# Attention stage: mean-square chain, score-maximum buffer and key-copy engine reworked

A Trainium2 kernel in raw Bass, reviewed for correctness before it was run.

## The reference

~~~python
import numpy as np
import jax
import jax.numpy as jnp
def _softmax(x, axis=-1):
    return jax.nn.softmax(x, axis=axis)
def _gelu(x):
    return jax.nn.gelu(x, approximate=True)
def _silu(x):
    return jax.nn.silu(x)
def _sigmoid(x):
    return jax.nn.sigmoid(x)
def _layernorm(x, axis=-1, eps=1e-05):
    m = jnp.mean(x, axis=axis, keepdims=True)
    v = jnp.var(x, axis=axis, keepdims=True)
    return (x - m) / jnp.sqrt(v + eps)
def _scatter_add(tgt, idx, src, axis=0):
    return tgt.at[idx].add(src)
def _segment_sum(src, seg, n):
    return jax.ops.segment_sum(src, seg, n)
kernel_name = 'mk_decoder_postln_d1_seqx_r8_f45a67'
def setup_inputs(seed: int=0):
    np.random.seed(seed)
    _w = jnp.asarray
    def _rec_inputs():
        import jax
        import jax.numpy as jnp
        _rk = jax.random.key(seed)
        x = -0.0002928 + 1 * jax.random.normal(jax.random.fold_in(_rk, 1), (64, 64, 128), jnp.float32)
        _lenS = 64 - jax.random.randint(jax.random.fold_in(_rk, 7), (64,), 0, max(1, 64 // 4) + 1, jnp.int32)
        _lenS2 = 64 - jax.random.randint(jax.random.fold_in(_rk, 8), (64,), 0, max(1, 64 // 4) + 1, jnp.int32)
        _ctx_1024P = jax.random.normal(jax.random.fold_in(_rk, 11), (64, 16, 128), jnp.float32)
        _ctx_1024c = jax.random.dirichlet(jax.random.fold_in(_rk, 511), 0.3 * jnp.ones((16,), jnp.float32), (64, 64))
        _ctx_1024t = jnp.einsum('bsk,bkd->bsd', _ctx_1024c, _ctx_1024P)
        _ctx_1024t = _ctx_1024t * jax.lax.rsqrt(jnp.mean(jnp.square(_ctx_1024t)) + 1e-12) * 0.953939
        ctx_1024 = -1.39393e-06 + 0.999914 * (_ctx_1024t + 0.3 * jax.random.normal(jax.random.fold_in(_rk, 611), (64, 64, 128), jnp.float32))
        return (x, ctx_1024)
    x, ctx_1024 = _rec_inputs()
    def _L0_attn_setup():
        import jax, jax.numpy as jnp
        import numpy as np
        H, D, CR, SEL_K = (8, 64, 32, 16)
        ROPE_DIM, THETA, WINDOW, GROUPS = (32, 10000.0, 64, 2)
        INTER, HID, QC = (64, 128, 32)
        NEG = -1e+30
        def _rope_cache(t):
            half = ROPE_DIM // 2
            inv = 1.0 / THETA ** (jnp.arange(half, dtype=jnp.float32) * 2.0 / ROPE_DIM)
            ang = jnp.arange(t, dtype=jnp.float32)[:, None] * inv[None, :]
            return (jnp.cos(ang), jnp.sin(ang))
        def _apply_partial_rope(x, cos, sin):
            half = ROPE_DIM // 2
            x1, x2, rest = (x[..., :half], x[..., half:ROPE_DIM], x[..., ROPE_DIM:])
            return jnp.concatenate([x1 * cos - x2 * sin, x1 * sin + x2 * cos, rest], -1)
        def _rmsnorm(x, g, eps=1e-06):
            return x * jax.lax.rsqrt(jnp.mean(x * x, -1, keepdims=True) + eps) * g
        key = jax.random.key(seed)
        ks = jax.random.split(key, 9)
        f = lambda k, shp, s: jax.random.normal(k, shp, jnp.float32) * s
        return {'h': f(ks[0], (1, 256, HID), 1.0), 'w_qc': f(ks[1], (HID, QC), QC ** (-0.5)), 'w_qup': f(ks[2], (QC, H * D), (H * D) ** (-0.5)), 'w_k': f(ks[3], (HID, D), HID ** (-0.5)), 'w_v': f(ks[4], (HID, D), HID ** (-0.5)), 'g_qnorm': jnp.ones((D,), jnp.float32), 'g_knorm': jnp.ones((D,), jnp.float32), 'w_gate': f(ks[5], (D, 3), 0.05), 'b_gate': jnp.zeros((3,), jnp.float32), 'sink_logit': f(ks[6], (H,), 0.1), 'w_out_group': f(ks[7], (GROUPS, H // GROUPS * D, INTER), 0.05), 'w_out': f(ks[8], (GROUPS * INTER, HID), 0.03)}
    _L0_attn_all = _L0_attn_setup()
    _L0_attn_in = {k: v for k, v in _L0_attn_all.items() if k in ('w_qc', 'w_qup', 'w_k', 'w_v', 'g_qnorm', 'g_knorm', 'w_gate', 'b_gate', 'sink_logit', 'w_out_group', 'w_out')}
    del _L0_attn_all
    def _L0_xattn_setup():
        import jax, jax.numpy as jnp
        import numpy as np
        H = 16
        D_MODEL = 128
        D_K = D_MODEL // H
        def _split_heads(x, B, S):
            return x.reshape(B, S, H, D_K).transpose(0, 2, 1, 3)
        key = jax.random.key(seed)
        ks = jax.random.split(key, 11)
        B, S, D = (2, 256, D_MODEL)
        sc = 1.0 / np.sqrt(D)
        return {'query': jax.random.normal(ks[0], (B, S, D), jnp.float32), 'key': jax.random.normal(ks[1], (B, S, D), jnp.float32), 'value': jax.random.normal(ks[2], (B, S, D), jnp.float32), 'Wq': jax.random.normal(ks[3], (D, D), jnp.float32) * sc, 'bq': jnp.zeros((D,), jnp.float32), 'Wk': jax.random.normal(ks[4], (D, D), jnp.float32) * sc, 'bk': jnp.zeros((D,), jnp.float32), 'Wv': jax.random.normal(ks[5], (D, D), jnp.float32) * sc, 'bv': jnp.zeros((D,), jnp.float32), 'Wo': jax.random.normal(ks[6], (D, D), jnp.float32) * sc, 'bo': jnp.zeros((D,), jnp.float32)}
    _L0_xattn_all = _L0_xattn_setup()
    _L0_xattn_in = {k: v for k, v in _L0_xattn_all.items() if k in ('Wq', 'bq', 'Wk', 'bk', 'Wv', 'bv', 'Wo', 'bo')}
    del _L0_xattn_all
    def _L0_ffn_setup():
        import jax, jax.numpy as jnp
        import numpy as np
        B, S, D = (1, 256, 128)
        I = 256
        E = 8
        K = 2
        LIMIT = 7.0
        ALPHA = 1.702
        EPS = 1e-05
        def _swiglu(h):
            x_glu = jnp.minimum(h[..., ::2], LIMIT)
            x_lin = jnp.clip(h[..., 1::2], -LIMIT, LIMIT)
            return x_glu * jax.nn.sigmoid(ALPHA * x_glu) * (x_lin + 1.0)
        def _moe(t, gate_w, gate_b, mlp1_w, mlp1_b, mlp2_w, mlp2_b):
            T = t.shape[0]
            logits = t @ gate_w + gate_b
            top_v, top_i = jax.lax.top_k(logits, K)
            probs = jax.nn.softmax(top_v, axis=-1)
            w = jnp.zeros((T, E), t.dtype).at[jnp.arange(T)[:, None], top_i].set(probs)
            def body(acc, ew):
                w1, b1, w2, b2, we = ew
                h = _swiglu(t @ w1 + b1)
                y = h @ w2 + b2
                return (acc + we[:, None] * y, None)
            acc0 = jnp.zeros((T, t.shape[1]), t.dtype)
            acc, _ = jax.lax.scan(body, acc0, (mlp1_w, mlp1_b, mlp2_w, mlp2_b, w.T))
            return acc
        key = jax.random.key(seed)
        ks = jax.random.split(key, 4)
        s = 0.02
        return {'x': jax.random.normal(ks[0], (B, S, D), jnp.float32), 'norm_scale': jnp.ones((D,), jnp.float32), 'gate_w': jax.random.normal(ks[1], (D, E), jnp.float32) * s, 'gate_b': jnp.zeros((E,), jnp.float32), 'mlp1_w': jax.random.normal(ks[2], (E, D, 2 * I), jnp.float32) * s, 'mlp1_b': jnp.zeros((E, 2 * I), jnp.float32), 'mlp2_w': jax.random.normal(ks[3], (E, I, D), jnp.float32) * s, 'mlp2_b': jnp.zeros((E, D), jnp.float32)}
    _L0_ffn_all = _L0_ffn_setup()
    _L0_ffn_in = {k: v for k, v in _L0_ffn_all.items() if k in ('norm_scale', 'gate_w', 'gate_b', 'mlp1_w', 'mlp1_b', 'mlp2_w', 'mlp2_b')}
    del _L0_ffn_all
    return {'x': x, 'ctx_1024': ctx_1024, 'L0_attn_w_qc': _L0_attn_in['w_qc'], 'L0_attn_w_qup': _L0_attn_in['w_qup'], 'L0_attn_w_k': _L0_attn_in['w_k'], 'L0_attn_w_v': _L0_attn_in['w_v'], 'L0_attn_g_qnorm': _L0_attn_in['g_qnorm'], 'L0_attn_g_knorm': _L0_attn_in['g_knorm'], 'L0_attn_w_gate': _L0_attn_in['w_gate'], 'L0_attn_b_gate': _L0_attn_in['b_gate'], 'L0_attn_sink_logit': _L0_attn_in['sink_logit'], 'L0_attn_w_out_group': _L0_attn_in['w_out_group'], 'L0_attn_w_out': _L0_attn_in['w_out'], 'L0_xattn_Wq': _L0_xattn_in['Wq'], 'L0_xattn_bq': _L0_xattn_in['bq'], 'L0_xattn_Wk': _L0_xattn_in['Wk'], 'L0_xattn_bk': _L0_xattn_in['bk'], 'L0_xattn_Wv': _L0_xattn_in['Wv'], 'L0_xattn_bv': _L0_xattn_in['bv'], 'L0_xattn_Wo': _L0_xattn_in['Wo'], 'L0_xattn_bo': _L0_xattn_in['bo'], 'L0_ffn_norm_scale': _L0_ffn_in['norm_scale'], 'L0_ffn_gate_w': _L0_ffn_in['gate_w'], 'L0_ffn_gate_b': _L0_ffn_in['gate_b'], 'L0_ffn_mlp1_w': _L0_ffn_in['mlp1_w'], 'L0_ffn_mlp1_b': _L0_ffn_in['mlp1_b'], 'L0_ffn_mlp2_w': _L0_ffn_in['mlp2_w'], 'L0_ffn_mlp2_b': _L0_ffn_in['mlp2_b']}
def reference(x, ctx_1024, L0_attn_w_qc, L0_attn_w_qup, L0_attn_w_k, L0_attn_w_v, L0_attn_g_qnorm, L0_attn_g_knorm, L0_attn_w_gate, L0_attn_b_gate, L0_attn_sink_logit, L0_attn_w_out_group, L0_attn_w_out, L0_xattn_Wq, L0_xattn_bq, L0_xattn_Wk, L0_xattn_bk, L0_xattn_Wv, L0_xattn_bv, L0_xattn_Wo, L0_xattn_bo, L0_ffn_norm_scale, L0_ffn_gate_w, L0_ffn_gate_b, L0_ffn_mlp1_w, L0_ffn_mlp1_b, L0_ffn_mlp2_w, L0_ffn_mlp2_b):
    import jax
    import jax.numpy as jnp
    def _L0_attn_ref(h, w_qc, w_qup, w_k, w_v, g_qnorm, g_knorm, w_gate, b_gate, sink_logit, w_out_group, w_out):
        import jax, jax.numpy as jnp
        import numpy as np
        H, D, CR, SEL_K = (8, 64, 32, 16)
        ROPE_DIM, THETA, WINDOW, GROUPS = (32, 10000.0, 64, 2)
        INTER, HID, QC = (64, 128, 32)
        NEG = -1e+30
        def _rope_cache(t):
            half = ROPE_DIM // 2
            inv = 1.0 / THETA ** (jnp.arange(half, dtype=jnp.float32) * 2.0 / ROPE_DIM)
            ang = jnp.arange(t, dtype=jnp.float32)[:, None] * inv[None, :]
            return (jnp.cos(ang), jnp.sin(ang))
        def _apply_partial_rope(x, cos, sin):
            half = ROPE_DIM // 2
            x1, x2, rest = (x[..., :half], x[..., half:ROPE_DIM], x[..., ROPE_DIM:])
            return jnp.concatenate([x1 * cos - x2 * sin, x1 * sin + x2 * cos, rest], -1)
        def _rmsnorm(x, g, eps=1e-06):
            return x * jax.lax.rsqrt(jnp.mean(x * x, -1, keepdims=True) + eps) * g
        b, t, _ = h.shape
        cos, sin = _rope_cache(t)
        q = (h @ w_qc @ w_qup).reshape(b, t, H, D).transpose(0, 2, 1, 3)
        q = _rmsnorm(_apply_partial_rope(q, cos, sin), g_qnorm)
        k = _rmsnorm(_apply_partial_rope(h @ w_k, cos, sin), g_knorm)
        v = h @ w_v
        scale = 1.0 / np.sqrt(D).astype(np.float32)
        qpos = jnp.arange(t)
        sink = jnp.broadcast_to(sink_logit[None, :, None, None], (b, H, t, 1))
        nb = t // CR
        kc = k[:, :nb * CR].reshape(b, nb, CR, D).mean(2)
        vc = v[:, :nb * CR].reshape(b, nb, CR, D).mean(2)
        comp_valid = ((jnp.arange(nb) + 1) * CR - 1)[None, :] <= qpos[:, None]
        any_blk = comp_valid.any(-1, keepdims=True)
        safe = jnp.where(any_blk, comp_valid, True)
        sc_raw = jnp.einsum('bhqd,bnd->bhqn', q, kc) * scale
        pc = jax.nn.softmax(jnp.concatenate([jnp.where(safe, sc_raw, NEG), sink], -1), -1)
        comp_out = jnp.einsum('bhqn,bnd->bhqd', pc[..., :nb], vc)
        comp_out = jnp.where(any_blk[None, None], comp_out, 0.0)
        sel_sc = jnp.where(comp_valid, sc_raw, -jnp.inf)
        top_idx = jax.lax.top_k(sel_sc, min(SEL_K, nb))[1]
        sel_blocks = (top_idx[..., :, None] == jnp.arange(nb)).any(-2)
        block_of = jnp.minimum(qpos // CR, nb - 1)
        causal = qpos[:, None] >= qpos[None, :]
        in_range = qpos < nb * CR
        tok_sel = sel_blocks[..., block_of] & (causal & in_range[None, :])[None, None]
        scores_full = jnp.einsum('bhqd,bkd->bhqk', q, k) * scale
        ps = jax.nn.softmax(jnp.where(tok_sel, scores_full, NEG), -1)
        sel_out = jnp.einsum('bhqk,bkd->bhqd', ps, v)
        sw = causal & (qpos[:, None] - qpos[None, :] < WINDOW)
        pw = jax.nn.softmax(jnp.concatenate([jnp.where(sw[None, None], scores_full, NEG), sink], -1), -1)
        sw_out = jnp.einsum('bhqk,bkd->bhqd', pw[..., :t], v)
        g = jax.nn.sigmoid(q @ w_gate + b_gate)
        g = g / jnp.clip(g.sum(-1, keepdims=True), 1e-06)
        mixed = g[..., 0:1] * comp_out + g[..., 1:2] * sel_out + g[..., 2:3] * sw_out
        x = mixed.transpose(0, 2, 1, 3).reshape(b, t, GROUPS, H // GROUPS * D)
        y = jnp.einsum('btgf,gfi->btgi', x, w_out_group).reshape(b, t, GROUPS * INTER)
        return y @ w_out
    def _L0_xattn_ref(query, key, value, Wq, bq, Wk, bk, Wv, bv, Wo, bo):
        import jax, jax.numpy as jnp
        import numpy as np
        H = 16
        D_MODEL = 128
        D_K = D_MODEL // H
        def _split_heads(x, B, S):
            return x.reshape(B, S, H, D_K).transpose(0, 2, 1, 3)
        B, S, D = query.shape
        q = _split_heads(query @ Wq + bq, B, S)
        k = _split_heads(key @ Wk + bk, B, key.shape[1])
        v = _split_heads(value @ Wv + bv, B, value.shape[1])
        scores = jnp.einsum('bhqd,bhkd->bhqk', q, k) / jnp.sqrt(jnp.asarray(D_K, q.dtype))
        p_attn = jax.nn.softmax(scores, axis=-1)
        x = jnp.einsum('bhqk,bhkd->bhqd', p_attn, v)
        x = x.transpose(0, 2, 1, 3).reshape(B, S, H * D_K)
        return x @ Wo + bo
    def _L0_ffn_ref(x, norm_scale, gate_w, gate_b, mlp1_w, mlp1_b, mlp2_w, mlp2_b):
        import jax, jax.numpy as jnp
        import numpy as np
        B, S, D = (1, 256, 128)
        I = 256
        E = 8
        K = 2
        LIMIT = 7.0
        ALPHA = 1.702
        EPS = 1e-05
        def _swiglu(h):
            x_glu = jnp.minimum(h[..., ::2], LIMIT)
            x_lin = jnp.clip(h[..., 1::2], -LIMIT, LIMIT)
            return x_glu * jax.nn.sigmoid(ALPHA * x_glu) * (x_lin + 1.0)
        def _moe(t, gate_w, gate_b, mlp1_w, mlp1_b, mlp2_w, mlp2_b):
            T = t.shape[0]
            logits = t @ gate_w + gate_b
            top_v, top_i = jax.lax.top_k(logits, K)
            probs = jax.nn.softmax(top_v, axis=-1)
            w = jnp.zeros((T, E), t.dtype).at[jnp.arange(T)[:, None], top_i].set(probs)
            def body(acc, ew):
                w1, b1, w2, b2, we = ew
                h = _swiglu(t @ w1 + b1)
                y = h @ w2 + b2
                return (acc + we[:, None] * y, None)
            acc0 = jnp.zeros((T, t.shape[1]), t.dtype)
            acc, _ = jax.lax.scan(body, acc0, (mlp1_w, mlp1_b, mlp2_w, mlp2_b, w.T))
            return acc
        Bx, Sx, Dx = x.shape
        ms = jnp.mean(x * x, axis=-1, keepdims=True)
        t = (x * jax.lax.rsqrt(ms + EPS) * norm_scale).reshape(Bx * Sx, Dx)
        y = _moe(t, gate_w, gate_b, mlp1_w, mlp1_b, mlp2_w, mlp2_b)
        return x + y.reshape(Bx, Sx, Dx)
    x = _layernorm(x + _L0_attn_ref(x, L0_attn_w_qc, L0_attn_w_qup, L0_attn_w_k, L0_attn_w_v, L0_attn_g_qnorm, L0_attn_g_knorm, L0_attn_w_gate, L0_attn_b_gate, L0_attn_sink_logit, L0_attn_w_out_group, L0_attn_w_out), axis=-1)
    x = _layernorm(x + _L0_xattn_ref(x, ctx_1024, ctx_1024, L0_xattn_Wq, L0_xattn_bq, L0_xattn_Wk, L0_xattn_bk, L0_xattn_Wv, L0_xattn_bv, L0_xattn_Wo, L0_xattn_bo), axis=-1)
    x = _layernorm(x + _L0_ffn_ref(x, L0_ffn_norm_scale, L0_ffn_gate_w, L0_ffn_gate_b, L0_ffn_mlp1_w, L0_ffn_mlp1_b, L0_ffn_mlp2_w, L0_ffn_mlp2_b), axis=-1)
    return x
_drawn_inputs = setup_inputs
def setup_inputs(seed=0):
    import zlib
    import numpy as np
    out = dict(_drawn_inputs(seed))
    spreads = {'L0_attn_g_qnorm': (1.0, 0.6),
     'L0_attn_g_knorm': (1.0, 0.6),
     'L0_attn_b_gate': (0.0, 2.0),
     'L0_xattn_bq': (0.0, 0.32),
     'L0_xattn_bk': (0.0, 2.0),
     'L0_xattn_bv': (0.0, 0.1),
     'L0_xattn_bo': (0.0, 0.1),
     'L0_ffn_norm_scale': (1.0, 0.6),
     'L0_ffn_gate_b': (0.0, 0.281),
     'L0_ffn_mlp1_b': (0.0, 0.8),
     'L0_ffn_mlp2_b': (0.0, 0.272)}
    factors = {'L0_attn_w_gate': 8.0,
     'L0_attn_sink_logit': 8.0,
     'L0_ffn_mlp1_w': 4.006,
     'L0_ffn_mlp2_w': 3.597}
    for name, (base, spread) in spreads.items():
        noise = np.random.default_rng([zlib.crc32(name.encode()), seed]).standard_normal(out[name].shape)
        drawn = base * np.exp(spread * noise) if base else spread * noise
        out[name] = jnp.asarray(drawn.astype(out[name].dtype))
    for name, factor in factors.items():
        out[name] = (out[name] * factor).astype(out[name].dtype)
    return out
~~~

## The kernel before

This version passed the check below.

Parts that the change does not touch are left out, as marked.

~~~python
import math
import numpy as np
import concourse.bass as bass
from concourse import mybir
from concourse.alu_op_type import AluOpType as ALU
from contextlib import ExitStack
F32 = mybir.dt.float32
BF16 = mybir.dt.bfloat16
F32R = mybir.dt.float32r
U32 = mybir.dt.uint32
I32 = mybir.dt.int32
HIGH = 0xFFFFF000
ACT = mybir.ActivationFunctionType
AX = mybir.AxisListType
P = 128
T = 64
NEG = -1.0e30
CAP = 4096
TRASH = 2 * CAP
ROW = P + 2
SPLIT = 20
PARTS = ((0, SPLIT), (SPLIT, CAP // P - SPLIT))
PART_PAIRS = tuple(n + 4 for t, n in PARTS)
PAIRS = sum(PART_PAIRS)
LISTS = (0, 8 * P * SPLIT + P)
DISP = 8 * CAP + 2 * P
# ... lines 27 to 38 left out
class Tile:
    def __init__(self, at, lag):
# ... lines 41 to 44 left out
        self.live = not self.static or 0 <= self.t < tiles
        self.u2, self.u4 = self.c % 2, self.c % 4
    def wait(self, eng, sem, per=1):
        eng.wait_ge(sem, (self.t + 1) * per)
# ... lines 49 to 60 left out
TABLES = {"table": 2 * 64 + 2 * 64 + 1 + 3 + 3 + 8 + 32 + 32 + 4 * 69 + P, "table64": 512 + 2 * P, "table32": P + 512}
# ... lines 62 to 64 left out
def attention(nc, x, xT, table, table64, table32, v_dram, x1, tiles, later, disp):
    H, D, W = 8, 64, 69
    GW = 4 * W
    LAG, U = 9, 4
    with ExitStack() as ctx:
        def sb(name, shape, dt=F32):
            return ctx.enter_context(nc.sbuf_tensor("a_" + name, shape, dt))
        def sem(name):
            return ctx.enter_context(nc.semaphore("a_" + name))
        tab = sb("tab", [P, 512 + TABLES["table"]])
        tab64 = sb("tab64", [D, TABLES["table64"]])
        tab32 = sb("tab32", [32, TABLES["table32"]])
        wqkv = tab[:, 0:640]
        gq, gk, gqc, wgate, bg, snk, cos, sin, maskf, idf = columns(
            tab[:, 640:], D, D, 1, 3, 3, H, 32, 32, GW, P)
        wogT, wout = (v.rearrange("p (g f) -> p g f", g=2) for v in columns(tab64[:, :], 512, 2 * P))
        wqcT, wqup = columns(tab32[:, :], P, H * D)
        wc = sb("wc", [P, 4, P])
        gg = sb("gg", [P, 2, D])
        wg = sb("wg", [P, 3])
        maskb = sb("maskb", [P, GW], BF16)
        idb = sb("idb", [P, P], BF16)
        halfneg = sb("halfneg", [P, 16])
        xTt = sb("xTt", [P, 2, P])
        xt = sb("xt", [P, 2, P])
        qk = sb("qk", [P, 4, 10, D])
        sq = sb("sq", [P, 2, 9, D])
        ta = sb("ta", [P, 9, 32])
        tb = sb("tb", [P, 9, 32])
        ss = sb("ss", [P, 9])
        ms = sb("ms", [P, 2, 10])
        rinv = sb("rinv", [P, 4, 10])
        kd = sb("kd", [P, 2, 2, D])
        VB = sb("VB", [P, 4, 2, P])
        qT = sb("qT", [P, 2, 4, P])
        KB = sb("KB", [P, 2, 2, W])
        mx = sb("mx", [P, H])
        s5 = sb("s5", [P, 2, H, 5])
        gl = sb("gl", [P, H, 3])
        nbg = sb("nbg", [P, 3])
        nb = sb("nb", [P, 2, H])
        u3 = sb("u3", [P, H, 3])
        mc = sb("mc", [P, H])
        arg = sb("arg", [P, 2, H, 7])
        ex = sb("ex", [P, 2, H, 7])
        den = sb("den", [P, 2, H, 3])
        dg = sb("dg", [P, H, 3])
        rdg = sb("rdg", [P, H, 3])
        dd = sb("dd", [P, H, 3])
        gs = sb("gs", [P, H])
        wt = sb("wt", [P, H, 3])
        pa = sb("pa", [P, 2, H])
        pc = sb("pc", [P, 2, H, 2])
        E = sb("E", [P, 4, H, D])
        Pm = sb("Pm", [P, 2, H, D])
        PT = sb("PT", [P, 4, P])
        mT = sb("mT", [P, 4, P])
        r = sb("r", [P, 2, P])
        st = sb("st", [P, 6])
        mv = sb("mv", [P, 2, 2])
        ve = sb("ve", [P, 1])
        rs = sb("rs", [P, 2])
        xo = sb("xo", [P, 2, P])
        ps = ctx.enter_context(nc.psum_tensor("a_ps", [P, 8, 512], F32))
        flat = ps[:, 0:2, :].rearrange("p a b -> p (a b)")
        ps_qk = flat[:, 0:9 * D].rearrange("p (h d) -> p h d", d=D)
        ps_qkv = flat[:, 0:10 * D].rearrange("p (h d) -> p h d", d=D)
        ps_y = ps[:, 1, 256:256 + P]
        ps_qT, ps_kT = ps[:, 2, :], ps[:, 3, 0:P]
        ps_S = ps[:, 4:6, 0:GW]
        ps_Sh = ps_S.rearrange("p a (h w) -> p a h w", w=W)
        ps_PT, ps_mT = ps[:, 6, :], ps[:, 7, :]
        loaded, factors_in = sem("loaded"), sem("factors_in")
        made = sem("made")
        prods, weights_kept = sem("prods"), sem("weights_kept")
        xT_in, x_in, stored = ([sem(f"{k}{i}") for i in range(2)] for k in ("xT_in", "x_in", "stored"))
        v_spread, v_kept = ([sem(f"{k}{i}") for i in range(4)] for k in ("v_spread", "v_kept"))
        sined, scores_kept, gate_args = sem("sined"), sem("scores_kept"), sem("gate_args")
        projected, kqv_copied, squared = sem("projected"), sem("kqv_copied"), sem("squared")
        roped, mean_sq, inv_rms, k_normed = sem("roped"), sem("mean_sq"), sem("inv_rms"), sem("k_normed")
        turned, qT_copied, kT_copied, k_means = sem("turned"), sem("qT_copied"), sem("kT_copied"), sem("k_means")
        scored, maxed, exped, args, small_exp = sem("scored"), sem("maxed"), sem("exped"), sem("args"), sem("small_exp")
        mixing, mixed, P_turned, PT_copied = sem("mixing"), sem("mixed"), sem("P_turned"), sem("PT_copied")
        summed, mT_copied, y_done, y_added = sem("summed"), sem("mT_copied"), sem("y_done"), sem("y_added")
        ln_var, ln_rstd, x1_done = sem("ln_var"), sem("ln_rstd"), sem("x1_done")
        dve_n, pool_n = sem("dve_n"), sem("pool_n")
        NLOAD = 2
        def rstd(t):
            if t + 7 < tiles:
                return rinv[:, (t + 7) % 4, 9:10], inv_rms, t + 8
            return rs[:, t % 2:t % 2 + 1], ln_rstd, t + 8 - tiles
        block = ctx.enter_context(nc.Block())
        @block.sync
        def _(sp):
# ... lines 159 to 163 left out
            def slot(at):
# ... lines 165 to 181 left out
                if b.live:
                    b.wait(sp, kqv_copied)
                    sp.dma_start(v_dram[bass.ds(b.t * P, P), :], qk[:, b.u4, 9, :]).then_inc(b.ring(v_kept), 16)
                e = Tile(at, 5)
                if e.live:
                    e.wait_ring(sp, v_kept, 16)
                    e.free(sp, summed, 4)
                    for q in range(2):
                        for h in range(2):
                            sp.dma_start(VB[D * h:D * h + D, e.u4, q, D * h:D * h + D],
                                         v_dram[bass.ds(e.t * P + D * q, D), :]).then_inc(e.ring(v_spread), 16)
                f = Tile(at, 7)
# ... lines 194 to 204 left out
        def _(pe):
# ... lines 206 to 215 left out
            def slot(at):
# ... lines 217 to 225 left out
                if e.live:
# ... lines 227 to 234 left out
                    for c in range(4):
                        for g in range(2):
                            for q in range(2):
                                last = nc.tensor.matmul(
                                    ps_Sh[D * q:D * q + D, g, c, :],
                                    qT[D * g:D * g + D, e.u2, c, D * q:D * q + D],
                                    KB[D * g:D * g + D, e.u2, q, :],
                                    start=False, stop=True, skip_group_check=True)
                    last.then_inc(scored, 1)
                if d.live:
                    d.wait(pe, roped)
                    d.wait(pe, k_normed)
                    d.free(pe, qT_copied, 1)
                    d.free(pe, kT_copied, 1)
                    for c in range(4):
                        nc.tensor.transpose(ps_qT[:, c * P:(c + 1) * P],
                                            qk[:, d.u4, 2 * c:2 * c + 2, :].rearrange("p h d -> p (h d)"), idf[:, :])
                    nc.tensor.transpose(ps_kT, kd[:, d.u2, :, :].rearrange("p h d -> p (h d)"),
                                        idf[:, :]).then_inc(turned, 1)
                if k.live:
                    k.wait(pe, mT_copied)
                    k.free(pe, y_added, 1)
                    before = Tile(at, 1)
                    if before.live:
                        before.wait(pe, squared)
                    for c in range(4):
                        last = nc.tensor.matmul(ps_y, mT[:, c, :], wc[:, c, :], start=(c == 0), stop=(c == 3))
                    last.then_inc(y_done, 1)
                if a.live:
                    a.wait_ring(pe, xT_in, 16)
                    a.free(pe, squared, 1)
                    if k.live:
                        k.wait(pe, y_added)
# ... lines 268 to 272 left out
                if h.live:
# ... lines 274 to 278 left out
                    for q in range(2):
                        last = nc.tensor.matmul(
                            ps_mT.rearrange("p (c t) -> p c t", c=4)[:, :, D * q:D * q + D],
                            VB[:, h.u4, q, :], PT[:, :, D * q:D * q + D], start=True, stop=True)
                    last.then_inc(summed, 1)
            unrolled(slot, tiles, LAG, U)
        @block.scalar
        def _(act):
            act.wait_ge(prods, 1)
            nc.scalar.activation(wqkv[:, 0:512], ps_qT, ACT.Copy).then_inc(weights_kept, 1)
            def slot(at):
                a, d, e, h = (Tile(at, n) for n in (0, 3, 4, 7))
                if h.live:
                    h.wait(act, P_turned)
                    h.free(act, summed, 1)
                    nc.scalar.activation(PT[:, :, :].rearrange("p c t -> p (c t)"), ps_PT,
                                         ACT.Copy).then_inc(PT_copied, 1)
                if d.live:
                    d.wait(act, turned)
                    d.free(act, scored, 2)
                    nc.scalar.activation(qT[:, d.u2, :, :].rearrange("p c t -> p (c t)"), ps_qT,
                                         ACT.Copy).then_inc(qT_copied, 1)
                    nc.scalar.activation(KB[:, d.u2, :, 0:D], ps_kT.rearrange("p (b k) -> p b k", b=2),
                                         ACT.Copy).then_inc(kT_copied, 1)
                if e.live:
                    e.wait(act, maxed)
                    e.free(act, mixed, 4)
                    e.free(act, mixing, 2)
                    for g in range(H):
                        last = nc.scalar.activation(E[:, e.u4, g, :], ps_Sh[:, g % 2, g // 2, 0:D], ACT.Exp,
                                                    bias=nb[:, e.u2, g:g + 1], scale=rinv[:, e.u4, g:g + 1],
                                                    accum_out=den[:, e.u2, g, 1:2])
                    last.then_inc(exped, 1)
                    e.wait(act, args)
                    e.wait(act, gate_args)
                    nc.scalar.activation(ex[:, e.u2, :, :], arg[:, e.u2, :, :], ACT.Exp).then_inc(small_exp, 1)
                if a.live:
                    a.wait(act, projected)
                    a.free(act, turned, 4)
                    a.wait_ring(act, v_kept, 16, back=4)
                    nc.scalar.activation(qk[:, a.u4, :, :], ps_qkv, ACT.Copy).then_inc(kqv_copied, 1)
                    a.free(act, mean_sq, 2)
                    nc.scalar.activation(sq[:, a.u2, :, :], ps_qk, ACT.Square).then_inc(squared, 1)
                    if a.t == 0:
                        act.wait_ge(prods, 2)
                        nc.scalar.activation(wc[:, :, :].rearrange("p c n -> p (c n)"), ps_mT,
                                             ACT.Copy).then_inc(weights_kept, 1)
                if h.live:
                    h.wait(act, summed)
                    h.free(act, y_done, 1)
                    nc.scalar.activation(mT[:, :, :].rearrange("p c t -> p (c t)"), ps_mT,
                                         ACT.Copy).then_inc(mT_copied, 1)
            unrolled(slot, tiles, LAG, U)
        @block.gpsimd
        def _(pool):
            n = Count(pool, pool_n)
            G = nc.gpsimd
            n.add(G.memset(halfneg[:, :], -0.5))
            G.memset(later.blank, 0.0).then_inc(later.pattern_made, 1)
            pool.wait_ge(later.pattern_made, 1)
            G.iota(later.pattern.rearrange("p (j d) -> p j d", d=ROW)[:, :, P:P + 1].bitcast(I32), [[1, later.FILL], [1, 1]],
                   base=TRASH, channel_multiplier=later.FILL).then_inc(later.pattern_made, 1)
            G.memset(later.VB[:, :, :, :, :], 0.0).then_inc(later.cleared, 1)
            G.memset(later.ones[:, :], 1.0).then_inc(later.cleared, 1)
# ... lines 343 to 352 left out
            def slot(at):
                b, e, f, k = (Tile(at, n) for n in (1, 4, 6, 8))
                if f.live:
                    f.wait(pool, mixing)
                    f.free(pool, P_turned, 2)
                    c = n.add(G.tensor_tensor(
                        Pm[:, f.u2, :, :], E[:, f.u4, :, :],
                        pa[:, f.u2, :].unsqueeze(2).to_broadcast([P, H, D]), ALU.mult))
                    n.upto(c)
# ... lines 362 to 365 left out
                if b.live:
                    b.wait(pool, kqv_copied)
                    b.free(pool, roped, 1)
                    q = qk[:, b.u4, 0:9, :]
                    G.tensor_tensor(tb[:, :, :].rearrange("p h (w k) -> p h w k", w=2),
                                    q[:, :, 0:32].rearrange("p h (w k) -> p h w k", w=2)[:, :, ::-1, :],
                                    sin[:, :].rearrange("p (w k) -> p w k", w=2).unsqueeze(1).to_broadcast([P, 9, 2, 16]),
                                    ALU.mult).then_inc(sined, 1)
                if e.live:
                    e.wait(pool, scores_kept)
                    e.free(pool, small_exp, 2)
                    c = n.add(G.tensor_tensor(gl[:, :, :], s5[:, e.u2, :, 2:5],
                                              rinv[:, e.u4, 0:H].unsqueeze(2).to_broadcast([P, H, 3]), ALU.mult))
                    n.upto(c)
                    G.tensor_tensor(arg[:, e.u2, :, 4:7], nbg[:, :].unsqueeze(1).to_broadcast([P, H, 3]),
                                    gl[:, :, :], ALU.subtract).then_inc(gate_args, 1)
                if k.live:
                    k.wait(pool, ln_var)
                if k.live and not b.live:
                    G.tensor_tensor(rs[:, k.u2:k.u2 + 1], ve[:, :], halfneg[:, 0:1], ALU.pow).then_inc(ln_rstd, 1)
                if b.live:
                    b.wait(pool, mean_sq)
                    b.free(pool, exped, 4)
                    b.free(pool, x1_done, 11)
                    w = 10 if k.live else 9
                    G.tensor_tensor(rinv[:, b.u4, 0:w], ms[:, b.u2, 0:w], halfneg[:, 0:w],
                                    ALU.pow).then_inc(inv_rms, 1)
            unrolled(slot, tiles, LAG, U)
        @block.vector
        def _(dve):
            n = Count(dve, dve_n)
            V = nc.vector
            n.add(V.memset(VB[:, :, :, :], 0.0))
            dve.wait_ge(loaded, 16 * NLOAD)
            n.add(V.tensor_copy(idb[:, :], idf[:, :]))
            n.add(V.tensor_copy(maskb[:, :], maskf[:, :]))
            n.add(V.tensor_copy(u3[:, :, 2], snk[:, :]))
            for h in range(2):
                n.add(V.scalar_tensor_tensor(gg[:, h, :], gq[:, :], D ** -0.5, gk[:, :], ALU.mult, ALU.mult))
            n.add(V.tensor_scalar(wg[:, :], wgate[:, :], gqc[:, 0:1], None, ALU.mult))
            n.settle()
            n.add(V.tensor_copy(KB[:, :, :, 66:69].rearrange("p b q w -> p (b q) w"),
                                wg[:, :].unsqueeze(1).to_broadcast([P, 4, 3])))
            n.settle()
            dve.sem_inc(made, 1)
            def slot(at):
                b, c, d, e, f, k, l = (Tile(at, m) for m in (1, 2, 3, 4, 5, 8, 9))
                if e.live:
                    e.wait(dve, scored)
                    n_max = n.add(V.tensor_reduce(mx[:, :].rearrange("p (h a) -> p a h", a=2),
                                                  ps_Sh[:, :, :, 0:D], AX.X, ALU.max))
                    e.free(dve, gate_args, 2)
                    V.tensor_copy(s5[:, e.u2, :, :].rearrange("p (h a) w -> p a h w", a=2),
                                  ps_Sh[:, :, :, D:W]).then_inc(scores_kept, 1)
                    n.upto(n_max)
                    e.wait(dve, inv_rms)
                    e.free(dve, exped, 2)
                    V.scalar_tensor_tensor(nb[:, e.u2, :], mx[:, :], -1.0, rinv[:, e.u4, 0:H], ALU.mult,
                                           ALU.mult).then_inc(maxed, 1)
                if k.live:
                    k.wait(dve, y_done)
                    k.wait_ring(dve, x_in, 16)
                    k.free(dve, x1_done, 2)
                    V.tensor_tensor(r[:, k.u2, :], ps_y, xt[:, k.u2, :], ALU.add).then_inc(y_added, 1)
                if b.live:
                    b.wait(dve, squared)
                    n_ss = n.add(V.tensor_reduce(ss[:, :], sq[:, b.u2, :, :], AX.X, ALU.add))
                if k.live:
                    k.wait(dve, y_added)
                    n_bn = n.add(V.bn_stats(st[:, :], r[:, k.u2, :]))
                if b.live:
                    n.upto(n_ss)
                    b.free(dve, inv_rms, 2)
                    V.tensor_scalar(ms[:, b.u2, 0:9], ss[:, :], 1.0 / D, 1e-6, ALU.mult, ALU.add).then_inc(mean_sq, 1)
                if k.live:
                    n.upto(n_bn)
                    n_mv = n.add(V.bn_aggr(mv[:, k.u2, :], st[:, :]))
                if d.live:
                    d.wait(dve, kT_copied)
                    V.tensor_reduce(KB[:, d.u2, :, 64:66],
                                    KB[:, d.u2, :, 0:D].rearrange("p b (n k) -> p b n k", n=2),
                                    AX.X, ALU.add).then_inc(k_means, 1)
                if k.live:
                    n.upto(n_mv)
                    if b.live and b.t >= 2:
                        dve.wait_ge(inv_rms, b.t - 1)
                    if not b.live:
                        dve.wait_ge(ln_rstd, max(k.t + 7 - tiles, 0))
                    V.tensor_scalar(ms[:, b.u2, 9:10] if b.live else ve[:, :], mv[:, k.u2, 1:2], 1e-5, None,
                                    ALU.add).then_inc(ln_var, 1)
                if l.live:
                    inv_std, done, count = rstd(l.t)
                    dve.wait_ge(done, count)
                    l.wait_ring(dve, stored, 16, back=2)
                    V.tensor_scalar(xo[:, l.u2, :], r[:, l.u2, :], mv[:, l.u2, 0:1], inv_std,
                                    ALU.subtract, ALU.mult).then_inc(x1_done, 1)
                if e.live:
                    e.wait(dve, scores_kept)
                    n_un = n.add(V.scalar_tensor_tensor(
                        u3[:, :, 0:2], s5[:, e.u2, :, 0:2], 1.0 / 32,
                        rinv[:, e.u4, 0:H].unsqueeze(2).to_broadcast([P, H, 2]), ALU.mult, ALU.mult))
                if b.live:
                    b.wait(dve, kqv_copied)
                    q = qk[:, b.u4, 0:9, :]
                    n_ta = n.add(V.tensor_tensor(ta[:, :, :], q[:, :, 0:32],
                                                 cos[:, :].unsqueeze(1).to_broadcast([P, 9, 32]), ALU.mult))
                if e.live:
                    n.upto(n_un)
                    n_mc = n.add(V.tensor_reduce(mc[:, :], u3[:, :, :], AX.X, ALU.max))
                    e.wait(dve, maxed)
                    e.free(dve, small_exp, 2)
                    n.add(V.tensor_tensor(arg[:, e.u2, :, 3], snk[:, :], nb[:, e.u2, :], ALU.add))
                if c.live:
                    c.wait(dve, inv_rms)
                    c.wait(dve, roped)
                    c.free(dve, turned, 2)
                    V.scalar_tensor_tensor(kd[:, c.u2, :, :], qk[:, c.u4, 8:9, :].to_broadcast([P, 2, D]),
                                           rinv[:, c.u4, 8:9], gg[:, :, :], ALU.mult,
                                           ALU.mult).then_inc(k_normed, 1)
                if e.live:
# ... lines 486 to 495 left out
                if f.live:
                    f.wait(dve, small_exp)
                    n_dg = n.add(V.tensor_scalar(dg[:, :, :], ex[:, f.u2, :, 4:7], 1.0, None, ALU.add))
                    n.add(V.tensor_reduce(den[:, f.u2, :, 0], ex[:, f.u2, :, 0:3], AX.X, ALU.add))
                    n_den = n.add(V.tensor_tensor(den[:, f.u2, :, 2], den[:, f.u2, :, 1], ex[:, f.u2, :, 3], ALU.add))
                    n.upto(n_dg)
# ... lines 502 to 504 left out
                    n.upto(n_rdg)
                    n.add(V.tensor_reduce(gs[:, :], rdg[:, :, :], AX.X, ALU.add))
                    n.settle()
                    n.add(V.scalar_tensor_tensor(dd[:, :, :], gs[:, :].unsqueeze(2).to_broadcast([P, H, 3]), 1e-6,
# ... lines 509 to 518 left out
class Later:
    FILL = 16
    FILLS = 8 * CAP // (P * FILL)
    CHUNK = P * FILL
    WIDTH = 5 * P + 8 + 4 + 6 * 8 + 3 + P + 4 + 8 * 2 * P
    def __init__(self, nc, ctx, ap):
        E, I = 8, 256
        def sb(name, shape, dt=F32):
            return ctx.enter_context(nc.sbuf_tensor("l_" + name, shape, dt))
        def sem(name):
            return ctx.enter_context(nc.semaphore("l_" + name))
# ... lines 530 to 566 left out
def cross_attention(nc, ctx, ps, x1, ctxT, biases, disp, block_table, tiles, later):
    H, D, T = 16, 8, 64
    LAG, U = 28, 4
    BATCHES = ((0, 8), (8, 8), (16, 4), (20, 4), (24, 4), (28, 4))
# ... lines 571 to 581 left out
    def sb(name, shape, dt=F32):
        return ctx.enter_context(nc.sbuf_tensor("x_" + name, shape, dt))
    def sem(name):
        return ctx.enter_context(nc.semaphore("x_" + name))
# ... lines 586 to 595 left out
    R = later.R
# ... lines 597 to 608 left out
    M = sb("M", [P, 2, 8, 8])
# ... lines 610 to 612 left out
    nbi = sb("nbi", [P, 8], I32)
    nb = sb("nb", [P, 8])
    one8 = sb("one8", [P, 8])
    cend = sb("cend", [P, 8])
# ... lines 617 to 628 left out
    KB = later.keys.rearrange("p (b q c k) -> p b q c k", b=3, q=2, c=8)
    mx = sb("mx", [P, H])
    sh = later.shifted[:, 0:2 * H * T].rearrange("p (b h k) -> p b h k", b=2, h=H)
    E = later.weights.rearrange("p (b h k) -> p b h k", b=2, h=H)
    PT = sb("PT", [P, 8, P])
# ... lines 634 to 641 left out
    ve = sb("ve", [P, 2, 2])
    ps_x, ps_y, ps_oT = ps[:, 0, 0:P], ps[:, 0, P:2 * P], ps[:, 0, 2 * P:3 * P]
    ps_q, ps_k = ps[:, 1, 0:P], ps[:, 1, P:2 * P]
    ps_v = ps[:, 1, 2 * P:3 * P].rearrange("p (b f) -> p b f", b=2)
    ps_S = ps[:, 3:5, :].rearrange("p a (h k) -> p (a h) k", k=T)
    ps_PT = ps[:, 5:7, :].rearrange("p a (c t) -> p (a c) t", t=P)
    ps_O = ps[:, 7, 0:256].rearrange("p (c n) -> p c n", n=32)
    ps_t, ps_lg, ps_cnt = ps[:, 2, 0:P], ps[:, 7, 256:264], ps[:, 7, 336:344]
    ps_rank = ps[:, 7, 272:336].rearrange("p (j e) -> p j e", e=8)
    bias_made, prepared, W1_scaled, W1_cut, B_part, B_rest = (
        sem(k) for k in ("bias_made", "prepared", "W1_scaled", "W1_cut", "B_part", "B_rest"))
# ... lines 653 to 661 left out
    x_turned, x1T_ready, projected, q_ready, k_ready, v_projected, v_ready = (
        sem(n) for n in ("x_turned", "x1T_ready", "projected", "q_ready", "k_ready", "v_projected", "v_ready"))
    scored, shifted, exped = sem("scored"), sem("shifted"), sem("exped")
    P_turned, PT_ready, summed, normed = sem("P_turned"), sem("PT_ready"), sem("summed"), sem("normed")
    o_turned, oT_ready, y_done, residual, y_added = (
# ... lines 667 to 677 left out
    def send_row(pool, t):
        B = batch_of[t]
# ... lines 680 to 687 left out
    def sync(sp):
        def slot(at):
            a, h = (Tile(at, n) for n in (0, 9))
            if a.live:
                a.free(sp, x_turned, 4)
                sp.dma_start(xa[:, a.u4, :], x1[a.t * P:a.t * P + P, :]).then_inc(xa_in[a.u4], 16)
                a.free(sp, v_projected, 8)
                sp.dma_start(ct[:, a.t % 8, :], ctxT[:, a.t * P:a.t * P + P]).then_inc(ct_in[a.u4], 16)
            if a.static and a.t == 0:
                sp.wait_ge(prepared, 2)
# ... lines 698 to 704 left out
    def tensor(pe):
# ... lines 706 to 711 left out
        def slot(at):
# ... lines 713 to 728 left out
            if d.live:
# ... lines 730 to 732 left out
                for g in range(2):
                    s = slice(T * g, T * g + T)
                    for q in range(2):
                        last = nc.tensor.matmul(
                            ps_S[T * q:T * q + T, 8 * g:8 * g + 8, :].rearrange("p h k -> p (h k)"),
                            qT[s, d.t % 6, T * q:T * q + T],
                            KB[s, d.t % 3, q, :, :].rearrange("p h k -> p (h k)"), start=True, stop=True)
                last.then_inc(scored, 1)
            if a.live:
                pe.wait_ge(*fourth(xa_in, a.t))
# ... lines 743 to 748 left out
            if a.live:
                nc.tensor.transpose(ps_x, xa[:, a.u4, :], idf[:, :]).then_inc(x_turned, 1)
            if h.live:
                nc.tensor.transpose(ps_oT, o_[:, h.u2, :], idf[:, :]).then_inc(o_turned, 1)
# ... lines 753 to 783 left out
            if z.t in last_of:
                B = last_of[z.t]
# ... lines 786 to 805 left out
            if f.live:
                f.wait(pe, PT_ready)
                f.wait(pe, v_ready)
                for c in range(8):
                    for q in range(2):
                        last = nc.tensor.matmul(ps_O[T * q:T * q + T, c, :], PT[:, c, T * q:T * q + T],
                                                VB[:, f.u4, q, c, :], start=True, stop=True)
                last.then_inc(summed, 1)
        def tally(part):
            B = (firsts, len(BATCHES))[part]
# ... lines 816 to 820 left out
    def scalar(act):
        def slot(at):
            a, b, v, e, f, h, m, w, z = (Tile(at, n) for n in (0, 1, 4, 6, 7, 9, 12, 1, 16))
            if z.t in last_of:
                B = last_of[z.t]
# ... lines 826 to 828 left out
            if e.live:
                e.wait(act, shifted)
                e.free(act, P_turned, 2)
                nc.scalar.activation(E[:, e.u2, :, :], sh[:, e.u2, :, :], ACT.Exp,
                                     scale=D ** -0.5).then_inc(exped, 1)
            if f.live:
                f.wait(act, P_turned)
                f.free(act, summed, 1)
                nc.scalar.activation(PT[:, :, :], ps_PT, ACT.Copy).then_inc(PT_ready, 1)
            if a.live:
                a.wait(act, x_turned)
                if h.live:
                    h.wait(act, o_turned)
                a.free(act, projected, 2)
                nc.scalar.activation(x1T[:, a.u2, :], ps_x, ACT.Copy).then_inc(x1T_ready, 1)
            if h.live:
                h.wait(act, o_turned)
                h.free(act, y_done, 2)
                nc.scalar.activation(oT[:, h.u2, :], ps_oT, ACT.Copy).then_inc(oT_ready, 1)
            if b.live:
                b.wait(act, projected)
                b.free(act, scored, 6)
                b.free(act, k_spread, 4)
                nc.scalar.activation(kT[:, b.u4, :], ps_k, ACT.Identity, bias=bkc[:, :]).then_inc(k_ready, 1)
                nc.scalar.activation(qT[:, b.t % 6, :], ps_q, ACT.Identity, bias=bqc[:, :]).then_inc(q_ready, 1)
            if v.live:
                v.wait(act, v_projected)
                v.free(act, summed, 4)
                for g in range(2):
                    s = slice(T * g, T * g + T)
                    last = nc.scalar.activation(
                        VB[s, v.u4, :, :, D * g:D * g + D],
                        ps_v[s, :, :].rearrange("p b (c d) -> p b c d", d=D),
                        ACT.Copy)
                last.then_inc(v_ready, 1)
            if m.live:
                m.wait(act, t_turned)
                m.free(act, logits, 2)
                nc.scalar.activation(tT[:, m.u2, :], ps_t, ACT.Copy).then_inc(tT_ready, 1)
            if 0 <= w.t < 8:
                e_ = w.t
                nc.scalar.activation(later.W1[:, e_, :], later.W1[:, e_, :], ACT.Copy,
                                     scale=later.ns[:, :]).then_inc(W1_scaled, 1)
            if 2 <= w.t < 10:
                e_ = w.t - 2
                act.wait_ge(W1_cut, e_ + 1)
                nc.scalar.activation(later.W1h[:, e_, :], W1c[:, e_ % 2, :], ACT.Copy).then_inc(later.W1_high, 1)
            if w.t == 15:
                act.wait_ge(B_rest, 1)
                nc.scalar.activation(Bpart[:, 0, :], Braw[:, :], ACT.Copy).then_inc(B_part, 1)
                nc.scalar.activation(later.Bs[0:8, :], Braw[0:8, :], ACT.Copy).then_inc(later.B_made, 1)
            if w.t == 17:
                act.wait_ge(B_rest, 2)
                nc.scalar.activation(Bpart[:, 1, :], Brest[:, 0, :], ACT.Copy).then_inc(B_part, 1)
                nc.scalar.activation(later.Bs[32:40, :], Brest[32:40, 0, :], ACT.Copy).then_inc(later.B_made, 1)
            if w.t == 19:
                act.wait_ge(B_rest, 3)
                nc.scalar.activation(later.Bs[64:72, :], Brest[64:72, 1, :], ACT.Copy).then_inc(later.B_made, 1)
        act.wait_ge(later.loaded, later.all_loaded)
        act.wait_ge(later.cleared, 7)
        unrolled(slot, tiles, LAG, U)
    def gpsimd(pool):
        G = nc.gpsimd
# ... lines 892 to 895 left out
        def slot(at):
            c, h, k, w = (Tile(at, n) for n in (3, 9, 10, 2))
            if c.live:
                c.wait(pool, k_ready)
                c.free(pool, scored, 3)
                G.tensor_tensor(
                    KB[:, c.t % 3, :, :, :],
                    kT[:, c.u4, :].rearrange("p (b k) -> p b k", b=2).unsqueeze(2).to_broadcast([P, 2, 8, T]),
                    hm[:, :].unsqueeze(1).unsqueeze(3).to_broadcast([P, 2, 8, T]),
                    ALU.mult).then_inc(k_spread, 1)
# ... lines 906 to 921 left out
    def vector(dve):
        n = later.count = Count(dve, dve_n)
        mark = [0]
        V = nc.vector
# ... lines 926 to 937 left out
        def slot(at):
# ... lines 939 to 984 left out
            if phase == 0:
                dve.wait_ge(lg_kept, BATCHES[B][0] + size)
                mark[0] = n.add(V.tensor_reduce(v_(m1), lgB, AX.X, ALU.max))
            if phase == 1:
                n.upto(mark[0])
# ... lines 990 to 1000 left out
            if d.live:
                d.wait(dve, scored)
                n_mx = n.add(V.tensor_reduce(mx[:, :], ps_S, AX.X, ALU.max))
            if phase == 0:
                n.upto(mark[0])
# ... lines 1006 to 1009 left out
            if phase == 2:
                n.upto(mark[0])
                mark[0] = n.add(V.tensor_reduce(v_(r2), eqrB, AX.X, ALU.max))
            if phase == 3:
                n.upto(mark[0])
# ... lines 1015 to 1116 left out
def experts(nc, ctx, ps, disp, block_table, Y, out, tiles, later, store_table, late, send_row):
    E, I = 8, 256
    NB, G, Q = 16, 4, 72
    groups = tiles // G
    PA = PART_PAIRS[0]
    early = SPLIT // G
    TAIL = PA + 4
    def sb(name, shape, dt=F32):
        return ctx.enter_context(nc.sbuf_tensor("m_" + name, shape, dt))
    def sem(name):
        return ctx.enter_context(nc.semaphore("m_" + name))
# ... lines 1128 to 1296 left out
    def scalar(act):
# ... lines 1298 to 1308 left out
        def high(p):
            act.wait_ge(t_cut, p + 1)
            if p >= 2:
                act.wait_ge(up, p - 1)
            nc.scalar.activation(th[:, p % 2, :, :], tTc[:, p % 2, :, :], ACT.Copy).then_inc(t_high, 1)
        finished = range(2 * (PAIRS + 2 - TAIL - 6))
        high(0)
        high(1)
        for s in range(PAIRS + 2):
            p, q, u = s, s - 2, s - 1
            if p < PAIRS:
# ... lines 1320 to 1322 left out
                nc.scalar.activation(sg[:, p % 2, :, :], ps_g[:, p % 2, :, :], ACT.Sigmoid,
                                     scale=1.702).then_inc(gated, 1)
            if q >= 0:
                act.wait_ge(down, q + 1)
# ... lines 1327 to 1336 left out
            if t < (SPLIT if s < PA else tiles):
                nc.scalar.activation(later.XO[:, t, :], later.XO[:, t, :], ACT.Copy,
                                     scale=later.c2[:, t:t + 1]).then_inc(doubled, 1)
            if 0 <= u < PAIRS:
                act.wait_ge(h_turned, u + 1)
                if u >= 2:
                    act.wait_ge(down, u - 1)
                nc.scalar.activation(hT[:, u % 2, :, :], ps_h, ACT.Copy).then_inc(hT_ready, 1)
            for t in (2 * (s - TAIL - 6), 2 * (s - TAIL - 6) + 1):
                if t in finished:
# ... lines 1347 to 1353 left out
    def gpsimd(pool):
        G_ = nc.gpsimd
# ... lines 1356 to 1384 left out
    def vector(dve):
        n = later.count
        V = nc.vector
# ... lines 1388 to 1451 left out
def build(nc, ap, out):
# ... lines 1453 to 1455 left out
    def scratch(name, shape, dt=F32):
        return nc.dram_tensor(name, shape, dt, kind="Internal").ap()
# ... lines 1458 to 1460 left out
    Y = scratch("y_dram", (TRASH, P))
    with ExitStack() as ctx:
        later = Later(nc, ctx, ap)
        attention(nc, *(ap[k] for k in ("x", "xT", "table", "table64", "table32")), v_dram, x1, tiles, later, disp)
        ps = ctx.enter_context(nc.psum_tensor("ps", [P, 8, 512], F32))
# ... lines 1466 to 1488 left out
def rope_tables():
# ... lines 1490 to 1493 left out
    return np.tile(np.concatenate([c, c], 1), (2, 1)), np.tile(np.concatenate([-s, s], 1), (2, 1))
def mask_table():
# ... lines 1496 to 1500 left out
    return np.tile(one, (1, 4)).astype(np.float32)
# ... lines 1502 to 1508 left out
_OUT = (64, 64, 128)
def kernel(**inputs):
# ... lines 1511 to 1540 left out
    ap = {k: nc.dram_tensor(f"in_{k}", v.shape, mybir.dt.from_np(v.dtype), kind="ExternalInput").ap()
          for k, v in arrays.items()}
    out = nc.dram_tensor("out_x", (x.shape[0], P), F32, kind="ExternalOutput").ap()
# ... lines 1544 to 1547 left out
~~~

## The change

The change shortens the attention stage's per-tile work. The square activation now scales by D^-0.5 into rows with one extra column preset to 1e-6, so a single reduction gives mean square plus epsilon, and the separate scale-and-add and its buffer go. The row maximum of the scores moves from SBUF to spare columns of a score bank in PSUM. The copy of the transposed keys into `KB` moves from the Scalar engine to the Vector engine, next to the block-mean reduction that reads it.

~~~diff
--- before.py
+++ after.py
@@ -87,19 +87,17 @@
         halfneg = sb("halfneg", [P, 16])
         xTt = sb("xTt", [P, 2, P])
         xt = sb("xt", [P, 2, P])
         qk = sb("qk", [P, 4, 10, D])
-        sq = sb("sq", [P, 2, 9, D])
+        sq = sb("sq", [P, 2, 9, D + 1])
         ta = sb("ta", [P, 9, 32])
         tb = sb("tb", [P, 9, 32])
-        ss = sb("ss", [P, 9])
         ms = sb("ms", [P, 2, 10])
         rinv = sb("rinv", [P, 4, 10])
         kd = sb("kd", [P, 2, 2, D])
         VB = sb("VB", [P, 4, 2, P])
         qT = sb("qT", [P, 2, 4, P])
         KB = sb("KB", [P, 2, 2, W])
-        mx = sb("mx", [P, H])
         s5 = sb("s5", [P, 2, H, 5])
         gl = sb("gl", [P, H, 3])
         nbg = sb("nbg", [P, 3])
         nb = sb("nb", [P, 2, H])
@@ -132,8 +130,9 @@
         ps_y = ps[:, 1, 256:256 + P]
         ps_qT, ps_kT = ps[:, 2, :], ps[:, 3, 0:P]
         ps_S = ps[:, 4:6, 0:GW]
         ps_Sh = ps_S.rearrange("p a (h w) -> p a h w", w=W)
+        ps_mx = ps[:, 4, 320:320 + H]
         ps_PT, ps_mT = ps[:, 6, :], ps[:, 7, :]
         loaded, factors_in = sem("loaded"), sem("factors_in")
         made = sem("made")
         prods, weights_kept = sem("prods"), sem("weights_kept")
@@ -297,10 +296,8 @@
                     d.wait(act, turned)
                     d.free(act, scored, 2)
                     nc.scalar.activation(qT[:, d.u2, :, :].rearrange("p c t -> p (c t)"), ps_qT,
                                          ACT.Copy).then_inc(qT_copied, 1)
-                    nc.scalar.activation(KB[:, d.u2, :, 0:D], ps_kT.rearrange("p (b k) -> p b k", b=2),
-                                         ACT.Copy).then_inc(kT_copied, 1)
                 if e.live:
                     e.wait(act, maxed)
                     e.free(act, mixed, 4)
                     e.free(act, mixing, 2)
@@ -317,9 +314,10 @@
                     a.free(act, turned, 4)
                     a.wait_ring(act, v_kept, 16, back=4)
                     nc.scalar.activation(qk[:, a.u4, :, :], ps_qkv, ACT.Copy).then_inc(kqv_copied, 1)
                     a.free(act, mean_sq, 2)
-                    nc.scalar.activation(sq[:, a.u2, :, :], ps_qk, ACT.Square).then_inc(squared, 1)
+                    nc.scalar.activation(sq[:, a.u2, :, 0:D], ps_qk, ACT.Square,
+                                     scale=D ** -0.5).then_inc(squared, 1)
                     if a.t == 0:
                         act.wait_ge(prods, 2)
                         nc.scalar.activation(wc[:, :, :].rearrange("p c n -> p (c n)"), ps_mT,
                                              ACT.Copy).then_inc(weights_kept, 1)
@@ -395,8 +393,9 @@
         def _(dve):
             n = Count(dve, dve_n)
             V = nc.vector
             n.add(V.memset(VB[:, :, :, :], 0.0))
+            n.add(V.memset(sq[:, :, :, D:D + 1], 1e-6))
             dve.wait_ge(loaded, 16 * NLOAD)
             n.add(V.tensor_copy(idb[:, :], idf[:, :]))
             n.add(V.tensor_copy(maskb[:, :], maskf[:, :]))
             n.add(V.tensor_copy(u3[:, :, 2], snk[:, :]))
@@ -411,37 +410,38 @@
             def slot(at):
                 b, c, d, e, f, k, l = (Tile(at, m) for m in (1, 2, 3, 4, 5, 8, 9))
                 if e.live:
                     e.wait(dve, scored)
-                    n_max = n.add(V.tensor_reduce(mx[:, :].rearrange("p (h a) -> p a h", a=2),
+                    n_max = n.add(V.tensor_reduce(ps_mx.rearrange("p (h a) -> p a h", a=2),
                                                   ps_Sh[:, :, :, 0:D], AX.X, ALU.max))
                     e.free(dve, gate_args, 2)
                     V.tensor_copy(s5[:, e.u2, :, :].rearrange("p (h a) w -> p a h w", a=2),
                                   ps_Sh[:, :, :, D:W]).then_inc(scores_kept, 1)
                     n.upto(n_max)
                     e.wait(dve, inv_rms)
                     e.free(dve, exped, 2)
-                    V.scalar_tensor_tensor(nb[:, e.u2, :], mx[:, :], -1.0, rinv[:, e.u4, 0:H], ALU.mult,
+                    V.scalar_tensor_tensor(nb[:, e.u2, :], ps_mx, -1.0, rinv[:, e.u4, 0:H], ALU.mult,
                                            ALU.mult).then_inc(maxed, 1)
                 if k.live:
                     k.wait(dve, y_done)
                     k.wait_ring(dve, x_in, 16)
                     k.free(dve, x1_done, 2)
                     V.tensor_tensor(r[:, k.u2, :], ps_y, xt[:, k.u2, :], ALU.add).then_inc(y_added, 1)
                 if b.live:
                     b.wait(dve, squared)
-                    n_ss = n.add(V.tensor_reduce(ss[:, :], sq[:, b.u2, :, :], AX.X, ALU.add))
+                    b.free(dve, inv_rms, 2)
+                    V.tensor_reduce(ms[:, b.u2, 0:9], sq[:, b.u2, :, :], AX.X, ALU.add).then_inc(mean_sq, 1)
                 if k.live:
                     k.wait(dve, y_added)
                     n_bn = n.add(V.bn_stats(st[:, :], r[:, k.u2, :]))
-                if b.live:
-                    n.upto(n_ss)
-                    b.free(dve, inv_rms, 2)
-                    V.tensor_scalar(ms[:, b.u2, 0:9], ss[:, :], 1.0 / D, 1e-6, ALU.mult, ALU.add).then_inc(mean_sq, 1)
                 if k.live:
                     n.upto(n_bn)
                     n_mv = n.add(V.bn_aggr(mv[:, k.u2, :], st[:, :]))
                 if d.live:
+                    d.wait(dve, turned)
+                    d.free(dve, scored, 2)
+                    V.tensor_copy(KB[:, d.u2, :, 0:D],
+                                  ps_kT.rearrange("p (b k) -> p b k", b=2)).then_inc(kT_copied, 1)
                     d.wait(dve, kT_copied)
                     V.tensor_reduce(KB[:, d.u2, :, 64:66],
                                     KB[:, d.u2, :, 0:D].rearrange("p b (n k) -> p b n k", n=2),
                                     AX.X, ALU.add).then_inc(k_means, 1)
~~~

## The check

The check is the build for the chip, then a run in the instruction-level simulator with its race detector on. The run must end, and the outputs must be finite and agree with the reference within bounds. The ways it can end:

A. it passes
B. a data race: two accesses to the same memory (SBUF, PSUM or DRAM) that nothing orders, a PSUM bank conflict among them
C. a semaphore race: a wait that different increments can meet, or an increment or clear that is not ordered with a wait and can change what the wait sees
D. deadlock or hang: instructions wait on each other for ever, whether the build finds the cycle, the simulator stops, or the run times out
E. NaN or inf turns up in an output or on the way
F. wrong values: finite, but they differ from the reference by more than the check allows
G. a read of memory that was never written or still holds another tile's data, or an access out of bounds
H. the build refuses the kernel: no space, an operand or instruction that the hardware rules do not allow, or a check of the builder such as low-precision accumulation
I. the chip stops the program with an error

## The review, before the run

**`ps_mx` in bank 4.** `ps_S` takes columns 0 to 275 of banks 4 and 5 (GW = 4·69 = 276). `ps_mx` takes 320 to 327 of bank 4, so no bytes overlap, but the bank is now shared for longer.
- The Vector engine writes `ps_mx` after `e.wait(dve, scored)`, when the tensor engine has finished the bank. It reads it back after `n.upto(n_max)`, so the same-engine read-after-write is covered.
- That read carries `then_inc(maxed, 1)`. The Exp waits `e.wait(act, maxed)`, so the Scalar engine does not enter bank 4 during the write or the read.
- The next tile's score matmuls must already wait for the Exp that reads `ps_Sh`. `exped` follows `maxed`, so the new read is covered too. That wait sits in omitted lines, but the earlier version needed it.
- The mask matmul's start flag clears written-bits over the whole bank. The Trainium skill's PSUM page says this leaves the data alone and that Vector writes ignore the bits. Each maximum is also written and read between two tiles' score groups.
- `scalar_tensor_tensor` has one PSUM tensor input (`ps_mx`), with `rinv` in SBUF, which respects the one-PSUM-input limit on that page. The output is fp32 and its `p a h` view is [P,2,4], matching the reduction.

**`KB` copy on the Vector engine.**
- `d.wait(dve, turned)` orders it after the transpose into bank 3. `d.free(dve, scored, 2)` protects the two-deep `KB` from the matmuls of tile t−2.
- `d.wait(dve, kT_copied)` before the mean reduction now waits on the engine's own increment, which covers the read-after-write.
- `kT_copied` still gets one increment per tile, now from one other engine. The tensor engine's `d.free(pe, kT_copied, 1)` keeps its meaning.
- In the attention code shown, only `ps_kT` uses bank 3. The Scalar engine's concurrent `qT` copy reads bank 2.

**Lost implied order.** `kT_copied` used to follow `qT_copied` on the Scalar queue, so `k_means` implied that `qT` was ready. This no longer holds. The score block must wait for `qT_copied` itself, and its waits are in the omitted lines just after `if e.live:`. The transpose block waits for `qT_copied` and `kT_copied` separately although one implied the other, so the score block very likely does too. This place deserves the least trust.

**Deadlock.** In slot s, `turned` comes from the tensor engine's `d` block. That needs `roped` and `k_normed`, made by the Vector engine in earlier slots, and `kT_copied` of tile t−1, made in slot s−1. None needs the Vector engine to have passed `d` in slot s. The old code already waited there on something downstream of `turned`. The Vector engine also waits `y_done` earlier in the slot, and the tensor engine issues that after `d`.

**`sq` and `ms`.**
- The memset covers column 64 of both halves and all nine rows. `n.settle()` completes it before the first slot, so the 65-wide reduction reads no unwritten bytes.
- The Scalar engine writes only 0:D. Interleaved disjoint writes already occur unordered in `arg` (column 3 by Vector, 4:7 by GpSimd).
- `mean_sq` now sits on the reduction that reads `sq`, so `a.free(act, mean_sq, 2)` protects the reuse exactly.
- `b.free(dve, inv_rms, 2)` still precedes the write to `ms[:, b.u2, 0:9]`. It waits for tile t−2, finished two slots back, so moving it earlier adds no cycle.
- Column 9 keeps its own wait before `ln_var`.

**Numerics.** The scale is 64^-0.5 = 0.125, applied before Square, giving x²/64 exactly up to rounding. The sum plus 1e-6 equals the old `ss/64 + 1e-6`. Everything stays fp32.

**Space and leftovers.** `sq` grows by 72 bytes per partition; `ss` and `mx` free 68. No visible line uses either afterwards. `n_ss` disappears with its only visible wait.

Chances: A 0.87, B 0.05, C 0.01, D 0.02, E 0.01, F 0.02, G 0.01, H 0.01, I 0.00.

Forecast: A

## The result

The version failed with a data race.

~~~text
RaceCondition: Single-core race (core 0)
WRITE(a_ta) without proper synchronization with prior op READ(a_ta) which is DVE instruction #12, but this WRITE is only synchronized with DVE instructions through #11.
Prior Instruction I-3727 : DVE TensorTensor wait:S[a_sined]>=1 out=[dt.float32@a_qk_set:[[2560, 128], [64, 9], [1, 32]]] in=[dt.float32@a_ta_set:[[288, 128], [1, 288]], dt.float32@a_tb_set:[[288, 128], [1, 288]]] op=AluOpType.add  update:S[a_roped]++1
Current Instruction I-3731 : DVE TensorTensor wait:S[a_kqv_copied]>=2 out=[dt.float32@a_ta_set:[[288, 128], [1, 288]]] in=[dt.float32@a_qk_set+640:[[2560, 128], [64, 9], [1, 32]], dt.float32@a_tab_set+783:[[1251, 128], [0, 9], [1, 32]]] op=AluOpType.mult  update:S[a_dve_n]++1
~~~

## The repair

A later version passed the same check. Against the failing version:

~~~diff
--- before.py
+++ after.py
@@ -460,18 +460,19 @@
                     V.tensor_scalar(xo[:, l.u2, :], r[:, l.u2, :], mv[:, l.u2, 0:1], inv_std,
                                     ALU.subtract, ALU.mult).then_inc(x1_done, 1)
                 if e.live:
                     e.wait(dve, scores_kept)
                     n_un = n.add(V.scalar_tensor_tensor(
                         u3[:, :, 0:2], s5[:, e.u2, :, 0:2], 1.0 / 32,
                         rinv[:, e.u4, 0:H].unsqueeze(2).to_broadcast([P, H, 2]), ALU.mult, ALU.mult))
                 if b.live:
                     b.wait(dve, kqv_copied)
+                    b.free(dve, roped, 1)
                     q = qk[:, b.u4, 0:9, :]
                     n_ta = n.add(V.tensor_tensor(ta[:, :, :], q[:, :, 0:32],
                                                  cos[:, :].unsqueeze(1).to_broadcast([P, 9, 32]), ALU.mult))
                 if e.live:
                     n.upto(n_un)
                     n_mc = n.add(V.tensor_reduce(mc[:, :], u3[:, :, :], AX.X, ALU.max))
                     e.wait(dve, maxed)
                     e.free(dve, small_exp, 2)
                     n.add(V.tensor_tensor(arg[:, e.u2, :, 3], snk[:, :], nb[:, e.u2, :], ALU.add))
~~~

## Why

The race is on `ta`, which the diff leaves alone. It is declared `ta = sb("ta", [P, 9, 32])`, a single buffer for all tiles. Each tile's rope multiply writes it (`n_ta = n.add(V.tensor_tensor(ta[:, :, :], ...`). A later add in the same slot reads it with `tb` and increments `roped`. That add is in left-out lines, but the tool prints it: its inputs are `a_ta_set` and `a_tb_set`, and it carries `update:S[a_roped]++1`.

Before the next tile overwrites `ta`, the Vector engine must have waited on something that proves the add finished. The old code did this by accident with `n.upto(n_ss)`. The sum-of-squares reduction was issued after the previous tile's add. Waiting for its count therefore covered the add as well, if a later Vector completion covers the earlier ones. The tool's wording "through #11" reads that way.

The change put the reduction's result straight into `ms` and moved its increment to `mean_sq`. The Vector engine waits on that nowhere in the printed code. `n.upto(n_ss)` went with the scale-and-add.

The message points to the fill of the pipeline. `b = Tile(at, 1)`, so tile 0 is roped in slot 1 and tile 1 in slot 2. Counting Vector instructions from 1, without the `sem_inc`:
- Setup: two memsets, three copies, two `gg` products, `wg` and the `KB` copy are #1 to #9.
- Slot 1: the reduction into `ms` is #10, the `ta` multiply #11, the add #12.

The count matches the tool's "#12". The bound #11 fits a wait for the multiply before the add, though that wait is not printed.

In slot 2 only `b` (tile 1) and `c` (tile 0) of the Vector stages are live. Before writing `ta` the engine waits for `squared` and for `kqv_copied` at 2. Both come from the Scalar engine, which in the printed code does not wait for tile 0's rope before signalling tile 1. `c.wait(dve, roped)` would supply the order, but it stands after the `ta` write in the slot. So #12 is not covered before that write.

Later slots are covered by other means:
- In slot 3, `d` is live, and `d.wait(dve, kT_copied)` waits for a Vector copy issued after tile 1's add.
- From slot 4, `n.upto(n_max)` waits for a reduction issued after the previous slot's add.

By this count only tile 1's write is exposed, and it is the one the tool names.

The repair is one line, `b.free(dve, roped, 1)`, before the multiply. The same call on GpSimd already guards the reuse of `tb`. Its body is left out, but its use shows that it waits for the increment of the tile one back. For tile 1 that is tile 0's `roped`, carried by the very add that reads `ta`. This cures the missing order. It cannot deadlock, because the awaited add comes earlier on the same queue. On later tiles it looks redundant.

The printed repair changes nothing else, and that version passes. So the PSUM maximum, the `KB` copy on the Vector engine, the extra `sq` column and the changed waits are all clean under this check. The run does not show whether tile 0's add would have read tile 1's products.

## On a chip

Harm looks unlikely but is not ruled out: the Trainium skill's TensorE page calls the Vector queue strict FIFO, its VectorE page says the next op does not start until the pipe empties, though it adds that an op that is not held starts earlier, and in slot 2 the reduction into `ms` runs between the read of `ta` and the write. Between consecutive Vector ops the VectorE page reports stale data for reads after writes, and there one intervening Vector op removed it; a write after a read in separate ops, like this one, is not covered, so this is inference from those pages and the code.

## The review in hindsight

The review passed over the fault in its last section: "`n_ss` disappears with its only visible wait." It checked that no remaining line needed the deleted name. It did not ask what else `n.upto(n_ss)` covered besides the deleted scale-and-add.

`ta` appears nowhere in the review, and the diff does not touch it. Yet the visible code gave the signs, although the add that reads `ta` was in left-out lines. `ta` has one buffer, its write had only `b.wait(dve, kqv_copied)` in front of it in its own block, and `c.wait(dve, roped)` came later in the slot. GpSimd's `b.free(pool, roped, 1)` showed that the sister buffer `tb` needed a guard. Walking slot 2 with only `b` and `c` live would have left no printed Vector self-wait between tile 0's add and the write.

The review did look for a lost implied order, but only for `qT_copied` on the Scalar queue. It named that as the least trusted place, and the passing repair leaves it unchanged. It gave B 0.05.

## What to carry to other kernels

When a change deletes an instruction together with its wait, list every earlier access on that engine which the wait also covered, including buffers the diff does not change. Single-buffered scratch reused on every trip comes first. Walk the first few slots of a software pipeline separately: stages that are not yet live contribute no waits, so an order that holds in the steady state can be missing in the fill.
